# A change to a kernel

A Trainium2 kernel in raw Bass. Each change is traced through the code before it is run; then its result is given, and at the end why.

## The inputs

From the reference program:

~~~python
kernel_name = 'mk_rec_standalone_d1_rec_r8_79e6eb'
_drawn_inputs = setup_inputs
def setup_inputs(seed: int=0):
    np.random.seed(seed)
    _w = jnp.asarray
    def _rec_inputs():
        import jax
        import jax.numpy as jnp
        _rk = jax.random.key(seed)
        r_x = jax.random.randint(jax.random.fold_in(_rk, 1), (1024, 32), 0, 1000, jnp.int32)
        return r_x
    r_x = _rec_inputs()
    def _L0_rec_setup():
        import jax, jax.numpy as jnp
        import numpy as np
        F = 32
        V = 1000
        D = 64
        B = 1024
        P = F * (F - 1) // 2
        IN = F * D + P
        H1, H2, OUT = (1024, 512, 1000)
        key = jax.random.key(seed)
        ks = jax.random.split(key, 8)
        x = jax.random.randint(ks[0], (B, F), 0, V)
        emb_tables = jax.random.normal(ks[1], (F, V, D), dtype=jnp.float32) * 0.05
        W1 = jax.random.normal(ks[2], (IN, H1), dtype=jnp.float32) * (1.0 / np.sqrt(IN))
        b1 = jnp.zeros((H1,), dtype=jnp.float32)
        W2 = jax.random.normal(ks[3], (H1, H2), dtype=jnp.float32) * (1.0 / np.sqrt(H1))
        b2 = jnp.zeros((H2,), dtype=jnp.float32)
        W3 = jax.random.normal(ks[4], (H2, OUT), dtype=jnp.float32) * (1.0 / np.sqrt(H2))
        b3 = jnp.zeros((OUT,), dtype=jnp.float32)
        return {'x': x, 'emb_tables': emb_tables, 'W1': W1, 'b1': b1, 'W2': W2, 'b2': b2, 'W3': W3, 'b3': b3}
    _L0_rec_all = _L0_rec_setup()
    _L0_rec_in = {k: v for k, v in _L0_rec_all.items() if k in ('emb_tables', 'W1', 'b1', 'W2', 'b2', 'W3', 'b3')}
    del _L0_rec_all
    return {'r_x': r_x, 'L0_rec_emb_tables': _L0_rec_in['emb_tables'], 'L0_rec_W1': _L0_rec_in['W1'], 'L0_rec_b1': _L0_rec_in['b1'], 'L0_rec_W2': _L0_rec_in['W2'], 'L0_rec_b2': _L0_rec_in['b2'], 'L0_rec_W3': _L0_rec_in['W3'], 'L0_rec_b3': _L0_rec_in['b3']}
def setup_inputs(seed=0):
    import zlib
    import numpy as np
    out = dict(_drawn_inputs(seed))
    spreads = {'L0_rec_b1': (0.0, 0.384), 'L0_rec_b2': (0.0, 0.312), 'L0_rec_b3': (0.0, 0.1)}
    factors = {'L0_rec_emb_tables': 5.513, 'L0_rec_W1': 5.502}
    for name, (base, spread) in spreads.items():
        noise = np.random.default_rng([zlib.crc32(name.encode()), seed]).standard_normal(out[name].shape)
        drawn = base * np.exp(spread * noise) if base else spread * noise
        out[name] = jnp.asarray(drawn.astype(out[name].dtype))
    for name, factor in factors.items():
        out[name] = (out[name] * factor).astype(out[name].dtype)
    return out
~~~

## The kernel

This version passes the check below. Parts that the changes do not touch are left out, as marked.

~~~python
import concourse.bass as bass
from concourse import mybir
from contextlib import ExitStack
P = 128
B, F, V, D = 1024, 32, 1000, 64
H1, H2, OUT = 1024, 512, 1000
NB = 256
BLOCKS = B // NB
BT = NB // P
KT = F * D // P
GT = 14
LOOKED_UP = ((12, 13, 14, 15),) + ((14, 15),) * (BLOCKS - 1)
GATHERED = tuple((KT - len(tiles)) // 2 for tiles in LOOKED_UP)
VC = 8
HOTS = 2
QB = NB // 4
GROUPS = QB // 16
CROSS = 4
OP = 1024
OT = OP // 8
RAWS = 4
RING = 4
XRING = 16
AHEAD = 3
LOADS_AHEAD = 6
def schedule():
    def emb(n, *tiles):
        for k in tiles:
            yield ("emb", n, k)
    def l2(n, k):
        yield ("l2", n, k)
        if k % 2 == 1:
            yield ("h2", n, k // 2)
    def l3(n, k):
        if n >= 0:
            yield ("l3", n, k)
            yield ("out", n, k)
    def first_block():
        yield ("ones", 0, 0)
        yield ("ones", 0, 1)
        for k in range(4):
            yield ("look", 0, 12 + k)
            yield ("tr", 0, k)
            if k < 3:
                yield ("ones", 0, 2 * k + 2)
            yield from emb(0, 12 + k)
            if k < 3:
                yield ("ones", 0, 2 * k + 3)
            yield from emb(0, k)
        yield ("tr", 0, 4)
        yield from emb(0, 4, 6)
        yield ("tr", 0, 5)
        yield from emb(0, 5)
    def later_block(n):
        yield from emb(n, 14, 0)
        yield ("tr", n, 1)
        yield from emb(n, 1)
        yield ("ones", n, 2)
        yield from l2(n - 1, 0)
        yield ("tr", n, 2)
        yield ("ones", n, 3)
        yield from emb(n, 2)
        yield from l2(n - 1, 1)
        yield ("look", n, 15)
        yield from emb(n, 3)
        yield from l2(n - 1, 2)
        yield ("tr", n, 3)
        yield from emb(n, 4)
        yield from l2(n - 1, 3)
        yield ("tr", n, 4)
        yield from emb(n, 15)
        yield from l3(n - 1, 0)
        yield ("tr", n, 5)
        yield from emb(n, 5)
        yield from l3(n - 1, 1)
        yield ("tr", n, 6)
        yield from emb(n, 6, 7)
    def products(n):
        more = n + 1 < BLOCKS
# ... lines 80 to 99 left out
        for k in range(CROSS):
            yield ("pair", n, k)
        yield ("h1", n)
        yield from l3(n - 1, 3)
    yield from first_block()
    for n in range(BLOCKS):
        if n > 0:
            yield from later_block(n)
# ... lines 108 to 112 left out
def gathers_before_period(n):
    return sum(8 * pairs for pairs in GATHERED[:n]) + 8 + 3 * (n - 1)
def recsys_kernel(nc, x, xt, tables, w1, w2, b2, w3, b3, ident_in, out):
    fp32, fp32r, i32 = mybir.dt.float32, mybir.dt.float32r, mybir.dt.int32
    ALU = mybir.AluOpType
    ACT = mybir.ActivationFunctionType
    ITEMS = list(schedule())
    STEPS = [item for item in ITEMS if item[0] in ("emb", "pair", "l2", "l3", "look")]
    STEP = {item: u for u, item in enumerate(STEPS)}
    SLOTS = [item for item in ITEMS if item[0] in ("tr", "look")]
    SLOT = {item: i for i, item in enumerate(SLOTS)}
    TR = {item: i for i, item in enumerate(item for item in ITEMS if item[0] == "tr")}
    LOOK = {item: i for i, item in enumerate(item for item in ITEMS if item[0] == "look")}
    LOOKED = list(LOOK)
    OUTS = [item for item in ITEMS if item[0] == "out"]
    def used_after(*item):
        return STEP[item] + 1
    def grams_before(*item):
        return sum(o[0] == "gram" for o in ITEMS[:ITEMS.index(item)])
    def slots_before(item):
        return sum(ITEMS.index(slot) < ITEMS.index(item) for slot in SLOTS)
    def outs_before(item):
        return sum(ITEMS.index(o) < ITEMS.index(item) for o in OUTS)
    gd = nc.dram_tensor("gram_scratch", [4 * F, F, QB], fp32, kind="Internal").ap()
    ctx = ExitStack()
    with ctx:
        def sb(name, shape, dt):
            return ctx.enter_context(nc.sbuf_tensor(name, shape, dt))
        def pb(name, shape, dt):
            return ctx.enter_context(nc.psum_tensor(name, shape, dt))
        def sem(name):
            return ctx.enter_context(nc.semaphore(name))
        xi = sb("xi", [P, BLOCKS * BT, F], i32)
        offs = sb("offs", [P, BLOCKS * BT, F], i32)
        idx = sb("idx", [P, BLOCKS * BT, F], i32)
        ident = sb("ident", [P, P], fp32)
        b2s = sb("b2s", [P, H2 // P], fp32)
        b3s = sb("b3s", [OT, OP // OT], fp32)
        warm = sb("warm", [OT, 1], fp32)
        vali = sb("vali", [P, VC], i32)
        vals = sb("vals", [P, VC], fp32)
        xb = sb("xb", [P, 2, 2, NB], i32)
        hot = sb("hot", [P, HOTS, VC, NB], fp32r)
        gap = sb("gap", [P, 256], i32)
        emb = sb("emb", [P, 2, GT, BT, 2 * D], fp32)
# ... lines 158 to 160 left out
        dg = sb("dg", [P, F, QB], fp32)
# ... lines 162 to 164 left out
        h1hi = sb("h1hi", [P, H1 // P, NB], fp32r)
        h1lo = sb("h1lo", [P, H1 // P, NB], fp32r)
        h2f = sb("h2f", [P, H2 // P, NB], fp32)
        h2hi = sb("h2hi", [P, H2 // P, NB], fp32r)
        h2lo = sb("h2lo", [P, H2 // P, NB], fp32r)
        res = sb("res", [OT, 2, 2 * NB], fp32)
        wraw = sb("wraw", [P, RAWS, H1], fp32)
        wsplit = sb("wsplit", [P, RING, 2 * H1], fp32r)
        h1p = pb("h1p", [P, 4, 512], fp32)
        misc = pb("misc", [P, 4, 512], fp32)
        l2p = misc[:, 2:4, :]
        s_const = sem("s_const")
        s_x = sem("s_x")
        s_offs = sem("s_offs")
        s_idx = sem("s_idx")
        s_vali = sem("s_vali")
# ... lines 181 to 188 left out
        s_used = sem("s_used")
        s_t = sem("s_t")
        s_xlo = sem("s_xlo")
        s_xhi = sem("s_xhi")
        s_ztr = sem("s_ztr")
        s_lookhi = sem("s_lookhi")
        s_zlook = sem("s_zlook")
        s_gram = sem("s_gram")
        s_dga = sem("s_dga")
        s_dgv = sem("s_dgv")
        s_gdw = sem("s_gdw")
        s_gc = sem("s_gc")
        s_gcones = sem("s_gcones")
        s_gchi = sem("s_gchi")
        s_gclo = sem("s_gclo")
        s_h1hi = sem("s_h1hi")
        s_h1lo = sem("s_h1lo")
        s_h2f = sem("s_h2f")
        s_h2hi = sem("s_h2hi")
        s_h2lo = sem("s_h2lo")
        s_sig = sem("s_sig")
        s_out = [sem(f"s_out{j}") for j in range(2)]
        block = ctx.enter_context(nc.Block())
        def width(kind):
            return OP if kind == "l3" else H1
        def whi(slot, w=H1):
            return wsplit[:, slot, 0:w]
        def wlo(slot, w=H1):
            return wsplit[:, slot, H1:H1 + w]
        def table_part(slot, half):
            return wsplit[:, slot, :].rearrange("p (g h d) -> p g h d", h=2, d=D)[:, :, half, :]
        def table_raw(u):
            return wraw[:, u % RAWS, :].rearrange("p (g d) -> p g d", d=D)
        def chunk_in_dram(kind, n, k):
            if kind == "emb":
                return w1[k]
            if kind == "pair":
                return w1[KT + k]
            return w2[k] if kind == "l2" else w3[k]
        def two_tiles(m):
            return slice(2 * m, 2 * m + 2)
        def bank_of(*item):
            return misc[:, SLOT[item] % 2, :].rearrange("p (k b) -> p k b", k=2)
        def by_quad(n, m, odd, t):
            half = bank_of("tr", n, m)[D * odd:D * (odd + 1), :, P * t:P * (t + 1)]
            return half.rearrange("d k (c q) -> d c q k", c=4)
        def z_of(m, odd, t):
            at = KT * odd + 2 * m
            return z[D * t:D * (t + 1), :, :, at:at + 2].rearrange("d q c k -> d c q k")
        def quads(half, t):
            return half[:, P * t:P * (t + 1)].rearrange("d (c q) -> d c q", c=4)
        def z_of_tile(k, odd, t):
            return z[D * t:D * (t + 1), :, :, KT * odd + k].rearrange("d q c -> d c q")
        def gram_diagonal(g, c):
            banks = misc[F * c:F * (c + 1), 2 * (g % 2):2 * (g % 2) + 2, :]
            return banks.rearrange("p t (q j) -> p j t q", q=8)[:, F * (c % 2):F * (c % 2 + 1), :, :]
        def dg_of(g, c):
            return dg[F * c:F * (c + 1), :, :].rearrange("p j (t q) -> p j t q", t=BT)[:, :, :, 8 * g:8 * g + 8]
        @block.sync
        def _(sp):
            def load(u):
                if u >= len(STEPS):
                    return
                kind, n, k = STEPS[u]
                if u >= RAWS:
                    sp.wait_ge(s_wlo, u - RAWS + 1)
                if kind == "look":
                    src = bass.AP(tensor=tables.tensor, offset=2 * k * V * D,
                                  ap=[[VC * D, P], [V * D, 2], [1, VC * D]])
                    sp.dma_start(wraw[:, u % RAWS, :].rearrange("p (f e) -> p f e", f=2),
                                 src).then_inc(s_raw[u % RAWS], 16)
                else:
                    sp.dma_start(wraw[:, u % RAWS, 0:width(kind)],
                                 chunk_in_dram(kind, n, k)).then_inc(s_raw[u % RAWS], 16)
            def load_x(i):
                if i >= len(LOOKED):
                    return
                _, n, k = LOOKED[i]
                if i >= 2:
                    sp.wait_ge(s_hot, 2 * (i - 1))
                src = bass.AP(tensor=xt.tensor, offset=2 * k * B + n * NB, ap=[[0, P], [B, 2], [1, NB]])
                sp.dma_start(xb[:, i % 2, :, :], src).then_inc(s_xb[i % 2], 16)
            sp.dma_start(xi[:], x).then_inc(s_x, 16)
            load_x(0)
            load(0)
            load(1)
            sp.dma_start(ident[:], ident_in).then_inc(s_const, 16)
            load_x(1)
            load(2)
            sp.dma_start(b2s[:], b2).then_inc(s_const, 16)
            sp.dma_start(b3s[:], b3).then_inc(s_const, 16)
            for u in range(3, LOADS_AHEAD):
                load(u)
            for kind, n, *k in ITEMS:
# ... lines 283 to 286 left out
                if kind == "gram":
                    if n > 0:
                        sp.wait_ge(s_gc, 128 * n)
                    sp.wait_ge(s_dga, GROUPS * (n + 1))
                    sp.wait_ge(s_dgv, GROUPS * (n + 1))
                    sp.dma_start(gd, dg[:]).then_inc(s_gdw, 16)
                if kind == "move":
                    sp.wait_ge(s_gdw, 16 * (n + 1))
                    if n > 0:
                        sp.wait_ge(s_gclo, n)
                    else:
                        sp.wait_ge(s_gcones, 1)
                    for kk in range(4):
                        for first, rows in ((0, 16), (16, F - 17)):
# ... lines 301 to 303 left out
                            sp.dma_start(gc[at:at + rows, :, :, :].rearrange("i c s q -> i c (s q)"),
                                         src).then_inc(s_gc, 16)
                if kind == "out":
                    j = k[0]
                    sp.wait_ge(s_sig, 4 * n + j + 1)
                    sp.dma_start(out.rearrange("(s p) b -> p s b", p=OT)[:, 2 * j:2 * j + 2, n * NB:(n + 1) * NB],
                                 res[:, j % 2, :].rearrange("p (s b) -> p s b", s=2)).then_inc(s_out[j % 2], 16)
            for j in range(2):
                sp.wait_ge(s_out[j], 32 * BLOCKS)
        @block.gpsimd
        def _(pool):
            nc.gpsimd.iota(offs[:], [[0, BLOCKS * BT], [V, F]], base=0, channel_multiplier=0).then_inc(s_offs, 1)
            nc.gpsimd.iota(vali[:], [[1, VC]], base=0, channel_multiplier=VC).then_inc(s_vali, 1)
            pool.wait_ge(s_vali, 1)
# ... lines 318 to 341 left out
        def _(act):
            def weight_hi(u):
                if u >= len(STEPS):
                    return
                w = width(STEPS[u][0])
                act.wait_ge(s_raw[u % RAWS], 16 * (u // RAWS + 1))
                if u >= RING:
                    act.wait_ge(s_used, u - RING + 1)
                if STEPS[u][0] == "look":
                    nc.scalar.copy(table_part(u % RING, 0), table_raw(u)).then_inc(s_whi, 1)
                else:
                    nc.scalar.copy(whi(u % RING, w), wraw[:, u % RAWS, 0:w]).then_inc(s_whi, 1)
            def transposed_hi(n, m):
                act.wait_ge(s_t, TR["tr", n, m] + 1)
                nc.scalar.copy(xhi[:, two_tiles(m), :], bank_of("tr", n, m)).then_inc(s_xhi, 1)
            def transposed_by_quad(n, m):
                act.wait_ge(s_xlo, SLOT["tr", n, m] + 1)
                for odd in range(2):
                    for t in range(BT):
                        last = nc.scalar.copy(z_of(m, odd, t), by_quad(n, m, odd, t))
                last.then_inc(s_ztr, 1)
            def looked_up_hi(n, k):
                act.wait_ge(s_used, used_after("look", n, k))
                read = bank_of("look", n, k)
                for f in range(2):
                    nc.scalar.copy(xhi[D * f:D * (f + 1), k, :], read[0:D, f, :])
                nc.scalar.copy(xlo[0:D, k, :], read[D:P, 0, :]).then_inc(s_lookhi, 1)
            def gram_copies(n):
                for g in range(GROUPS):
                    act.wait_ge(s_gram, GROUPS * n + g + 1)
                    for c in range(2):
                        last = nc.scalar.copy(dg_of(g, c), gram_diagonal(g, c))
                    last.then_inc(s_dga, 1)
            def pairs_hi(n):
                act.wait_ge(s_gc, 128 * (n + 1))
                if n > 0:
                    act.wait_ge(s_used, used_after("pair", n - 1, CROSS - 1))
                nc.scalar.copy(gchi[:].rearrange("p s (t c q) -> p (s t) c q", t=BT, c=4),
                               gc[:].rearrange("p c s (t q) -> p (s t) c q", t=BT)).then_inc(s_gchi, 1)
            def h1_out(n):
                act.wait_ge(s_used, used_after("pair", n, CROSS - 1))
                for j in range(4):
                    nc.scalar.activation(h1hi[:, 2 * j:2 * j + 2, :], h1p[:, j, :].rearrange("p (i b) -> p i b", i=2),
                                         ACT.Relu).then_inc(s_h1hi, 1)
            def h2_out(n, bank):
                act.wait_ge(s_used, used_after("l2", n, 2 * bank + 1))
                if n > 0:
                    act.wait_ge(s_h2lo, 2 * n)
                for i in range(2):
                    j = 2 * bank + i
                    nc.scalar.activation(h2f[:, j, :], l2p[:, bank, NB * i:NB * (i + 1)], ACT.Relu,
                                         bias=b2s[:, j:j + 1]).then_inc(s_h2f, 1)
            def outputs(n, j):
                act.wait_ge(s_used, used_after("l3", n, j))
                if 2 * n + j // 2 > 0:
                    act.wait_ge(s_out[j % 2], 16 * (2 * n + j // 2))
                for i in range(2):
                    last = nc.scalar.activation(res[:, j % 2, NB * i:NB * (i + 1)],
                                                l2p[0:OT, j % 2, NB * i:NB * (i + 1)], ACT.Sigmoid,
                                                bias=b3s[:, 2 * j + i:2 * j + i + 1])
                last.then_inc(s_sig, 1)
            for u in range(AHEAD):
                weight_hi(u)
            act.wait_ge(s_const, 48)
            nc.scalar.activation(warm[:], b3s[:, 0:1], ACT.Sigmoid)
            to_quads = None
            for kind, n, *k in ITEMS:
                if (kind, n, *k) in STEP:
# ... lines 410 to 418 left out
                if kind == "gram":
                    if n > 0:
                        act.wait_ge(s_gdw, 16 * n)
                    gram_copies(n)
                if kind == "pairs":
                    pairs_hi(n)
                if kind == "h1":
                    h1_out(n)
                if kind == "h2":
                    h2_out(n, k[0])
                if kind == "out":
                    outputs(n, k[0])
        @block.vector
        def _(dve):
            dve.wait_ge(s_x, 16)
            dve.wait_ge(s_offs, 1)
            nc.vector.tensor_tensor(idx[:, 0:BT, :], xi[:, 0:BT, :], offs[:, 0:BT, :], ALU.add).then_inc(s_idx, 1)
            nc.vector.tensor_tensor(idx[:, BT:, :], xi[:, BT:, :], offs[:, BT:, :], ALU.add).then_inc(s_idx, 1)
            def weight_lo(u):
                if u >= len(STEPS):
# ... lines 439 to 451 left out
            def transposed_lo(n, m):
                dve.wait_ge(s_xhi, TR["tr", n, m] + 1)
                nc.vector.tensor_tensor(xlo[:, two_tiles(m), :], bank_of("tr", n, m),
                                        xhi[:, two_tiles(m), :].bitcast(fp32), ALU.subtract).then_inc(s_xlo, 1)
# ... lines 456 to 465 left out
            def gram_copies(n):
                for g in range(GROUPS):
                    dve.wait_ge(s_gram, GROUPS * n + g + 1)
                    for c in range(2, 4):
                        last = nc.vector.tensor_copy(dg_of(g, c), gram_diagonal(g, c))
                    last.then_inc(s_dgv, 1)
            def pairs_lo(n):
                dve.wait_ge(s_gchi, n + 1)
                nc.vector.tensor_tensor(gclo[:].rearrange("p s (t c q) -> p (s t) c q", t=BT, c=4),
                                        gc[:].rearrange("p c s (t q) -> p (s t) c q", t=BT),
                                        gchi[:].bitcast(fp32).rearrange("p s (t c q) -> p (s t) c q", t=BT, c=4),
                                        ALU.subtract).then_inc(s_gclo, 1)
            def split(full, hi, lo, j, full_at, hi_sem, hi_at, lo_sem):
                two = slice(2 * j, 2 * j + 2)
                dve.wait_ge(*full_at)
                nc.vector.tensor_copy(hi[:, two, :], full[:, two, :]).then_inc(hi_sem, 1)
                dve.wait_ge(hi_sem, hi_at)
                nc.vector.tensor_tensor(lo[:, two, :], full[:, two, :], hi[:, two, :].bitcast(fp32),
                                        ALU.subtract).then_inc(lo_sem, 1)
            def h1_split(n):
                if n > 0:
                    dve.wait_ge(s_used, used_after("l2", n - 1, 3))
                for j in range(4):
                    dve.wait_ge(s_h1hi, 4 * n + j + 1)
                    two = slice(2 * j, 2 * j + 2)
                    nc.vector.scalar_tensor_tensor(h1lo[:, two, :], h1p[:, j, :].rearrange("p (i b) -> p i b", i=2), 0.0,
                                                   h1hi[:, two, :].bitcast(fp32), ALU.max,
                                                   ALU.subtract).then_inc(s_h1lo, 1)
            def h2_split(n, j):
                if n > 0:
                    dve.wait_ge(s_used, used_after("l3", n - 1, 3))
                split(h2f, h2hi, h2lo, j, (s_h2f, 4 * n + 2 * j + 2), s_h2hi, 2 * n + j + 1, s_h2lo)
            def compare(h):
                i, f = divmod(h, 2)
                dve.wait_ge(s_xb[i % 2], 16 * (i // 2 + 1))
                if h >= HOTS:
                    dve.wait_ge(s_used, used_after(*LOOKED[(h - HOTS) // 2]))
                for c in range(VC):
                    last = nc.vector.tensor_scalar(hot[:, h % HOTS, c, :], xb[:, i % 2, f, :],
                                                   vals[:, c:c + 1], None, ALU.is_equal)
                last.then_inc(s_hot, 1)
# ... lines 507 to 512 left out
            for kind, n, *k in ITEMS:
# ... lines 514 to 521 left out
                if (kind, n, *k) == ("tr", 0, 4):
                    nc.vector.memset(gc[:], 1.0).then_inc(s_gcones, 1)
                if kind == "gram":
                    if n > 0:
                        dve.wait_ge(s_gdw, 16 * n)
                    gram_copies(n)
                if kind == "pairs":
                    pairs_lo(n)
                if kind == "h1":
                    h1_split(n)
                if kind == "h2":
                    h2_split(n, k[0])
        @block.tensor
        def _(pe):
            def three(dst, slot, cols, hi, lo, start, stop):
                nc.tensor.matmul(dst, whi(slot)[:, cols], hi, start=start, stop=False, skip_group_check=True)
                nc.tensor.matmul(dst, whi(slot)[:, cols], lo, start=False, stop=False, skip_group_check=True)
                return nc.tensor.matmul(dst, wlo(slot)[:, cols], hi, start=False, stop=stop,
                                        skip_group_check=True)
            def slot_free(i, n):
                if i >= 2:
                    pe.wait_ge(*((s_ztr, TR[SLOTS[i - 2]] + 1) if SLOTS[i - 2] in TR else
                                 (s_zlook, LOOK[SLOTS[i - 2]] + 1)))
                if n > 0 and i < slots_before(("gram", n - 1)) + 2:
                    pe.wait_ge(s_dga, GROUPS * n)
                    pe.wait_ge(s_dgv, GROUPS * n)
            def transposes(n, m):
                i = SLOT["tr", n, m]
                if (n, m) == (0, 0):
                    pe.wait_ge(s_const, 48)
                pe.wait_ge(s_emb[n % 2][m], 128 * sum(("tr", b, m) in TR for b in range(n % 2, n + 1, 2)))
                slot_free(i, n)
                for k in range(2):
                    for t in range(BT):
                        last = nc.tensor.transpose(misc[:, i % 2, NB * k + P * t:NB * k + P * (t + 1)],
                                                   emb[:, n % 2, 2 * m + k, t, :], ident[:])
                last.then_inc(s_t, 1)
            def look_up(n, k, slot):
                i, a = SLOT["look", n, k], LOOK["look", n, k]
                slot_free(i, n)
                for f in range(2):
                    pe.wait_ge(s_hot, 2 * a + f + 1)
                    for c in range(VC):
                        last = nc.tensor.matmul(misc[:, i % 2, NB * f:NB * (f + 1)],
                                                wsplit[:, slot, P * (VC * f + c):P * (VC * f + c + 1)],
                                                hot[:, (2 * a + f) % HOTS, c, :], start=(f, c) == (0, 0),
                                                stop=c == VC - 1, skip_group_check=True)
                return last
            def gram(n):
                before = SLOTS[:slots_before(("gram", n))]
                pe.wait_ge(s_ztr, sum(slot in TR for slot in before))
                pe.wait_ge(s_zlook, sum(slot in LOOK for slot in before))
                if n > 0:
                    pe.wait_ge(s_sig, outs_before(("gram", n)))
                for g in range(GROUPS):
                    if g >= 2:
                        pe.wait_ge(s_dga, GROUPS * n + g - 1)
                        pe.wait_ge(s_dgv, GROUPS * n + g - 1)
                    for q in range(8):
                        for h in range(2):
                            for t in range(BT):
                                zq = z[D * t:D * (t + 1), 8 * g + q, 2 * h:2 * h + 2, :].rearrange("d c f -> d (c f)")
                                last = nc.tensor.matmul(misc[D * h:D * (h + 1), 2 * (g % 2) + t, D * q:D * (q + 1)],
                                                        zq, zq, start=True, stop=True)
                    last.then_inc(s_gram, 1)
            def layer1(kind, n, k, slot):
                if kind == "emb":
                    if k in LOOKED_UP[n]:
                        pe.wait_ge(s_xlo, SLOT["look", n, k] + 1)
                    else:
                        pe.wait_ge(s_xlo, SLOT["tr", n, k // 2] + 1)
                    hi, lo = xhi[:, k, :], xlo[:, k, :]
                else:
                    pe.wait_ge(s_gclo, n + 1)
                    hi, lo = gchi[:, k, :], gclo[:, k, :]
                first, final = (kind, k) == ("emb", LOOKED_UP[n][0]), (kind, k) == ("pair", CROSS - 1)
                for j in range(H1 // P):
                    if first and n > 0 and j % 2 == 0:
                        pe.wait_ge(s_h1lo, 4 * (n - 1) + j // 2 + 1)
                    last = three(h1p[:, j // 2, NB * (j % 2):NB * (j % 2 + 1)], slot,
                                 slice(P * j, P * (j + 1)), hi, lo, first and j % 2 == 0, final)
                return last
            def layer2(n, k, slot):
                bank, half = k // 2, k % 2
                if k == 0:
                    if n > 0:
                        pe.wait_ge(s_sig, 4 * n)
                    pe.wait_ge(s_dga, GROUPS * grams_before("l2", n, k))
                    pe.wait_ge(s_dgv, GROUPS * grams_before("l2", n, k))
                for c in range(4):
                    if bank == 0 and c % 2 == 0:
                        pe.wait_ge(s_h1lo, 4 * n + 2 * half + c // 2 + 1)
                    for i in range(2):
                        last = three(l2p[:, bank, NB * i:NB * (i + 1)], slot,
                                     slice(2 * P * c + P * i, 2 * P * c + P * (i + 1)),
                                     h1hi[:, 4 * half + c, :], h1lo[:, 4 * half + c, :],
                                     (half, c, i) == (0, 0, 0), (half, c) == (1, 3))
                return last
            def layer3(n, k, slot):
                if k == 0:
                    pe.wait_ge(s_h2lo, 2 * n + 1)
                if k >= 2:
                    pe.wait_ge(s_sig, 4 * n + k - 1)
                    pe.wait_ge(s_dga, GROUPS * grams_before("l3", n, k))
                    pe.wait_ge(s_dgv, GROUPS * grams_before("l3", n, k))
                for c in range(H2 // P):
                    if (k, c) == (0, 2):
                        pe.wait_ge(s_h2lo, 2 * n + 2)
                    for i in range(2):
                        last = three(l2p[0:OT, k % 2, NB * i:NB * (i + 1)], slot,
                                     slice(2 * OT * c + OT * i, 2 * OT * c + OT * (i + 1)),
                                     h2hi[:, c, :], h2lo[:, c, :], (c, i) == (0, 0), c == 3)
                return last
            for kind, n, *k in ITEMS:
                if kind == "tr":
                    transposes(n, k[0])
                if kind == "gram":
                    gram(n)
                if (kind, n, *k) in STEP:
                    u = STEP[kind, n, k[0]]
                    pe.wait_ge(s_wlo, u + 1)
                    if kind in ("emb", "pair"):
                        last = layer1(kind, n, k[0], u % RING)
# ... lines 645 to 653 left out
    rows = np.full((CROSS, P), -1)
# ... lines 655 to 662 left out
def kernel(r_x, L0_rec_emb_tables, L0_rec_W1, L0_rec_b1, L0_rec_W2, L0_rec_b2, L0_rec_W3, L0_rec_b3):
# ... lines 664 to 668 left out
    rows = pair_rows()
    w_pair = np.zeros((CROSS * P, H1), w1_in.dtype)
    w_pair[rows.ravel() >= 0] = w1_in[rows[rows >= 0]]
    w_pair[F - 1] = np.asarray(L0_rec_b1)
    w1 = np.concatenate([w1_in[:F * D], w_pair]).reshape(KT + CROSS, P, H1)
    w2 = np.asarray(L0_rec_W2).reshape(2, 4, P, 2, 2 * P).transpose(3, 0, 2, 1, 4).reshape(4, P, 8 * P)
    w3_in = np.asarray(L0_rec_W3)
    w3 = np.concatenate([w3_in, np.zeros((H2, OP - OUT), w3_in.dtype)], axis=1).reshape(4, P, 4, 2 * OT).transpose(2, 1, 0, 3).reshape(4, P, 8 * OT)
    arrays = {
        "x": np.asarray(r_x).reshape(BLOCKS * BT, P, F).transpose(1, 0, 2),
        "xt": np.asarray(r_x).T,
        "tables": np.concatenate([np.asarray(L0_rec_emb_tables).reshape(F * V, D), np.zeros((VC * P - V, D), np.float32)]),
        "w1": w1,
        "w2": w2,
        "b2": np.asarray(L0_rec_b2).reshape(H2 // P, P).T,
        "w3": w3,
        "b3": np.concatenate([np.asarray(L0_rec_b3), np.zeros(OP - OUT, np.float32)]).reshape(OP // OT, OT).T,
        "ident": np.eye(P, dtype=np.float32),
    }
    nc = bacc.Bacc("TRN2", target_bir_lowering=False, num_devices=1)
    args = [nc.dram_tensor(k + "_dram", v.shape, mb.dt.from_np(v.dtype), kind="ExternalInput").ap()
            for k, v in arrays.items()]
    out = nc.dram_tensor("out_dram", (OP, B), mb.dt.float32, kind="ExternalOutput").ap()
    recsys_kernel(nc, *args, out)
    r = run_bass_kernel_spmd(nc, [{k + "_dram": np.ascontiguousarray(v) for k, v in arrays.items()}], core_ids=[0])
    return np.ascontiguousarray(np.asarray(r.results[0]["out_dram"])[:OUT].T)
~~~

## The check

Each version is built for the chip and then run in the instruction-level simulator with its race detector on. The run must end, and the outputs must be finite and agree with the reference within bounds. A version can fail by a data race, a semaphore race, a deadlock, NaN or inf, wrong values, a read of memory that it has not written, or a refusal by the build. The simulator fills memory that was never written with NaN and refuses most reads of bytes that still belong to an earlier tile.

## Change 1, to the kernel above

~~~diff
--- before.py
+++ after.py
@@ -16,8 +16,7 @@
 QB = NB // 4
 GROUPS = QB // 16
 CROSS = 4
-OP = 1024
-OT = OP // 8
+HO = OUT // 2
 RAWS = 4
 RING = 4
 XRING = 16
@@ -34,7 +33,8 @@
     def l3(n, k):
         if n >= 0:
             yield ("l3", n, k)
-            yield ("out", n, k)
+            if k % 2 == 1:
+                yield ("out", n, k // 2)
     def first_block():
         yield ("ones", 0, 0)
         yield ("ones", 0, 1)
@@ -52,9 +52,14 @@
         yield ("tr", 0, 5)
         yield from emb(0, 5)
     def later_block(n):
-        yield from emb(n, 14, 0)
+        yield from emb(n, 14)
+        yield ("th", n - 1, 0)
+        yield ("th", n - 1, 1)
+        yield from emb(n, 0)
+        yield ("th", n - 1, 2)
         yield ("tr", n, 1)
         yield from emb(n, 1)
+        yield ("th", n - 1, 3)
         yield ("ones", n, 2)
         yield from l2(n - 1, 0)
         yield ("tr", n, 2)
@@ -100,7 +105,13 @@
         for k in range(CROSS):
             yield ("pair", n, k)
         yield ("h1", n)
+        if not more:
+            yield ("th", n, 0)
+            yield ("th", n, 1)
         yield from l3(n - 1, 3)
+        if not more:
+            yield ("th", n, 2)
+            yield ("th", n, 3)
     yield from first_block()
     for n in range(BLOCKS):
         if n > 0:
@@ -119,10 +130,12 @@
     ITEMS = list(schedule())
     STEPS = [item for item in ITEMS if item[0] in ("emb", "pair", "l2", "l3", "look")]
     STEP = {item: u for u, item in enumerate(STEPS)}
-    SLOTS = [item for item in ITEMS if item[0] in ("tr", "look")]
+    SLOTS = [item for item in ITEMS if item[0] in ("tr", "look", "th")]
     SLOT = {item: i for i, item in enumerate(SLOTS)}
     TR = {item: i for i, item in enumerate(item for item in ITEMS if item[0] == "tr")}
     LOOK = {item: i for i, item in enumerate(item for item in ITEMS if item[0] == "look")}
+    READY = {item: i for i, item in enumerate(item for item in ITEMS if item[0] in ("tr", "look"))}
+    TH = {item: i for i, item in enumerate(item for item in ITEMS if item[0] == "th")}
     LOOKED = list(LOOK)
     OUTS = [item for item in ITEMS if item[0] == "out"]
     def used_after(*item):
@@ -147,8 +160,8 @@
         idx = sb("idx", [P, BLOCKS * BT, F], i32)
         ident = sb("ident", [P, P], fp32)
         b2s = sb("b2s", [P, H2 // P], fp32)
-        b3s = sb("b3s", [OT, OP // OT], fp32)
-        warm = sb("warm", [OT, 1], fp32)
+        b3s = sb("b3s", [P, OUT], fp32)
+        warm = sb("warm", [P, 1], fp32)
         vali = sb("vali", [P, VC], i32)
         vals = sb("vals", [P, VC], fp32)
         xb = sb("xb", [P, 2, 2, NB], i32)
@@ -167,13 +180,15 @@
         h2f = sb("h2f", [P, H2 // P, NB], fp32)
         h2hi = sb("h2hi", [P, H2 // P, NB], fp32r)
         h2lo = sb("h2lo", [P, H2 // P, NB], fp32r)
-        res = sb("res", [OT, 2, 2 * NB], fp32)
+        res = sb("res", [P, 2, HO], fp32)
         wraw = sb("wraw", [P, RAWS, H1], fp32)
         wsplit = sb("wsplit", [P, RING, 2 * H1], fp32r)
         h1p = pb("h1p", [P, 4, 512], fp32)
         misc = pb("misc", [P, 4, 512], fp32)
         l2p = misc[:, 2:4, :]
+        h1s = dg.rearrange("p j q -> p (j q)").rearrange("p (t o) -> p t o", t=BT)
         s_const = sem("s_const")
+        s_b3 = sem("s_b3")
         s_x = sem("s_x")
         s_offs = sem("s_offs")
         s_idx = sem("s_idx")
@@ -201,16 +216,21 @@
         s_gcones = sem("s_gcones")
         s_gchi = sem("s_gchi")
         s_gclo = sem("s_gclo")
+        s_h1p = sem("s_h1p")
+        s_h1s = sem("s_h1s")
+        s_th = sem("s_th")
         s_h1hi = sem("s_h1hi")
         s_h1lo = sem("s_h1lo")
         s_h2f = sem("s_h2f")
         s_h2hi = sem("s_h2hi")
         s_h2lo = sem("s_h2lo")
+        s_l3 = sem("s_l3")
+        s_biased = sem("s_biased")
         s_sig = sem("s_sig")
         s_out = [sem(f"s_out{j}") for j in range(2)]
         block = ctx.enter_context(nc.Block())
         def width(kind):
-            return OP if kind == "l3" else H1
+            return 2 * HO if kind == "l3" else H1
         def whi(slot, w=H1):
             return wsplit[:, slot, 0:w]
         def wlo(slot, w=H1):
@@ -276,7 +296,6 @@
             load_x(1)
             load(2)
             sp.dma_start(b2s[:], b2).then_inc(s_const, 16)
-            sp.dma_start(b3s[:], b3).then_inc(s_const, 16)
             for u in range(3, LOADS_AHEAD):
                 load(u)
             for kind, n, *k in ITEMS:
@@ -290,6 +309,8 @@
                     sp.wait_ge(s_dga, GROUPS * (n + 1))
                     sp.wait_ge(s_dgv, GROUPS * (n + 1))
                     sp.dma_start(gd, dg[:]).then_inc(s_gdw, 16)
+                    if n == 0:
+                        sp.dma_start(b3s[:], bass.AP(tensor=b3.tensor, offset=0, ap=[[0, P], [1, OUT]])).then_inc(s_b3, 16)
                 if kind == "move":
                     sp.wait_ge(s_gdw, 16 * (n + 1))
                     if n > 0:
@@ -304,10 +325,11 @@
                             sp.dma_start(gc[at:at + rows, :, :, :].rearrange("i c s q -> i c (s q)"),
                                          src).then_inc(s_gc, 16)
                 if kind == "out":
-                    j = k[0]
-                    sp.wait_ge(s_sig, 4 * n + j + 1)
-                    sp.dma_start(out.rearrange("(s p) b -> p s b", p=OT)[:, 2 * j:2 * j + 2, n * NB:(n + 1) * NB],
-                                 res[:, j % 2, :].rearrange("p (s b) -> p s b", s=2)).then_inc(s_out[j % 2], 16)
+                    half = k[0]
+                    for t in range(BT):
+                        sp.wait_ge(s_sig, 4 * n + 2 * half + t + 1)
+                        sp.dma_start(out[n * NB + P * t:n * NB + P * (t + 1), HO * half:HO * (half + 1)],
+                                     res[:, t, :]).then_inc(s_out[t], 16)
             for j in range(2):
                 sp.wait_ge(s_out[j], 32 * BLOCKS)
         @block.gpsimd
@@ -355,7 +377,7 @@
                 act.wait_ge(s_t, TR["tr", n, m] + 1)
                 nc.scalar.copy(xhi[:, two_tiles(m), :], bank_of("tr", n, m)).then_inc(s_xhi, 1)
             def transposed_by_quad(n, m):
-                act.wait_ge(s_xlo, SLOT["tr", n, m] + 1)
+                act.wait_ge(s_xlo, READY["tr", n, m] + 1)
                 for odd in range(2):
                     for t in range(BT):
                         last = nc.scalar.copy(z_of(m, odd, t), by_quad(n, m, odd, t))
@@ -379,10 +401,18 @@
                 nc.scalar.copy(gchi[:].rearrange("p s (t c q) -> p (s t) c q", t=BT, c=4),
                                gc[:].rearrange("p c s (t q) -> p (s t) c q", t=BT)).then_inc(s_gchi, 1)
             def h1_out(n):
-                act.wait_ge(s_used, used_after("pair", n, CROSS - 1))
-                for j in range(4):
-                    nc.scalar.activation(h1hi[:, 2 * j:2 * j + 2, :], h1p[:, j, :].rearrange("p (i b) -> p i b", i=2),
-                                         ACT.Relu).then_inc(s_h1hi, 1)
+                act.wait_ge(s_gdw, 16 * (n + 1))
+                for half in range(2):
+                    for t in range(BT):
+                        if (half, t) == (1, BT - 1):
+                            act.wait_ge(s_used, used_after("pair", n, CROSS - 1))
+                        else:
+                            act.wait_ge(s_h1p, 3 * n + 2 * half + t + 1)
+                        nc.scalar.activation(h1s[:, t, 512 * half:512 * (half + 1)], h1p[:, 2 * half + t, :],
+                                             ACT.Relu).then_inc(s_h1s, 1)
+            def h1_hi(n, m):
+                act.wait_ge(s_th, TH["th", n, m] + 1)
+                nc.scalar.copy(h1hi[:, two_tiles(m), :], bank_of("th", n, m)).then_inc(s_h1hi, 1)
             def h2_out(n, bank):
                 act.wait_ge(s_used, used_after("l2", n, 2 * bank + 1))
                 if n > 0:
@@ -391,19 +421,14 @@
                     j = 2 * bank + i
                     nc.scalar.activation(h2f[:, j, :], l2p[:, bank, NB * i:NB * (i + 1)], ACT.Relu,
                                          bias=b2s[:, j:j + 1]).then_inc(s_h2f, 1)
-            def outputs(n, j):
-                act.wait_ge(s_used, used_after("l3", n, j))
-                if 2 * n + j // 2 > 0:
-                    act.wait_ge(s_out[j % 2], 16 * (2 * n + j // 2))
-                for i in range(2):
-                    last = nc.scalar.activation(res[:, j % 2, NB * i:NB * (i + 1)],
-                                                l2p[0:OT, j % 2, NB * i:NB * (i + 1)], ACT.Sigmoid,
-                                                bias=b3s[:, 2 * j + i:2 * j + i + 1])
-                last.then_inc(s_sig, 1)
+            def outputs(n, half):
+                for t in range(BT):
+                    act.wait_ge(s_biased, 4 * n + 2 * half + t + 1)
+                    nc.scalar.activation(res[:, t, :], res[:, t, :], ACT.Sigmoid).then_inc(s_sig, 1)
             for u in range(AHEAD):
                 weight_hi(u)
-            act.wait_ge(s_const, 48)
-            nc.scalar.activation(warm[:], b3s[:, 0:1], ACT.Sigmoid)
+            act.wait_ge(s_const, 32)
+            nc.scalar.activation(warm[:], b2s[:, 0:1], ACT.Sigmoid)
             to_quads = None
             for kind, n, *k in ITEMS:
                 if (kind, n, *k) in STEP:
@@ -424,6 +449,8 @@
                     pairs_hi(n)
                 if kind == "h1":
                     h1_out(n)
+                if kind == "th":
+                    h1_hi(n, k[0])
                 if kind == "h2":
                     h2_out(n, k[0])
                 if kind == "out":
@@ -482,15 +509,22 @@
                 dve.wait_ge(hi_sem, hi_at)
                 nc.vector.tensor_tensor(lo[:, two, :], full[:, two, :], hi[:, two, :].bitcast(fp32),
                                         ALU.subtract).then_inc(lo_sem, 1)
-            def h1_split(n):
-                if n > 0:
-                    dve.wait_ge(s_used, used_after("l2", n - 1, 3))
-                for j in range(4):
-                    dve.wait_ge(s_h1hi, 4 * n + j + 1)
-                    two = slice(2 * j, 2 * j + 2)
-                    nc.vector.scalar_tensor_tensor(h1lo[:, two, :], h1p[:, j, :].rearrange("p (i b) -> p i b", i=2), 0.0,
-                                                   h1hi[:, two, :].bitcast(fp32), ALU.max,
-                                                   ALU.subtract).then_inc(s_h1lo, 1)
+            def h1_lo(n, m):
+                dve.wait_ge(s_h1hi, TH["th", n, m] + 1)
+                nc.vector.tensor_tensor(h1lo[:, two_tiles(m), :], bank_of("th", n, m),
+                                        h1hi[:, two_tiles(m), :].bitcast(fp32), ALU.subtract).then_inc(s_h1lo, 1)
+            def biased(n, half):
+                if (n, half) == (0, 0):
+                    dve.wait_ge(s_b3, 16)
+                for t in range(BT):
+                    if t == 0:
+                        dve.wait_ge(s_l3, 2 * n + half + 1)
+                    else:
+                        dve.wait_ge(s_used, used_after("l3", n, 2 * half + 1))
+                    if 2 * n + half > 0:
+                        dve.wait_ge(s_out[t], 16 * (2 * n + half))
+                    nc.vector.tensor_tensor(res[:, t, :], l2p[:, t, 0:HO], b3s[:, HO * half:HO * (half + 1)],
+                                            ALU.add).then_inc(s_biased, 1)
             def h2_split(n, j):
                 if n > 0:
                     dve.wait_ge(s_used, used_after("l3", n - 1, 3))
@@ -527,8 +561,10 @@
                     gram_copies(n)
                 if kind == "pairs":
                     pairs_lo(n)
-                if kind == "h1":
-                    h1_split(n)
+                if kind == "th":
+                    h1_lo(n, k[0])
+                if kind == "out":
+                    biased(n, k[0])
                 if kind == "h2":
                     h2_split(n, k[0])
         @block.tensor
@@ -538,19 +574,38 @@
                 nc.tensor.matmul(dst, whi(slot)[:, cols], lo, start=False, stop=False, skip_group_check=True)
                 return nc.tensor.matmul(dst, wlo(slot)[:, cols], hi, start=False, stop=stop,
                                         skip_group_check=True)
-            def slot_free(i, n):
+            def by_sample(dst, slot, cols, hi, lo, start, stop):
+                nc.tensor.matmul(dst, hi, whi(slot)[:, cols], start=start, stop=False, skip_group_check=True)
+                nc.tensor.matmul(dst, lo, whi(slot)[:, cols], start=False, stop=False, skip_group_check=True)
+                return nc.tensor.matmul(dst, hi, wlo(slot)[:, cols], start=False, stop=stop, skip_group_check=True)
+            def slot_free(i):
                 if i >= 2:
-                    pe.wait_ge(*((s_ztr, TR[SLOTS[i - 2]] + 1) if SLOTS[i - 2] in TR else
-                                 (s_zlook, LOOK[SLOTS[i - 2]] + 1)))
-                if n > 0 and i < slots_before(("gram", n - 1)) + 2:
-                    pe.wait_ge(s_dga, GROUPS * n)
-                    pe.wait_ge(s_dgv, GROUPS * n)
+                    last = SLOTS[i - 2]
+                    if last in TR:
+                        pe.wait_ge(s_ztr, TR[last] + 1)
+                    elif last in LOOK:
+                        pe.wait_ge(s_zlook, LOOK[last] + 1)
+                    else:
+                        pe.wait_ge(s_h1lo, TH[last] + 1)
+                grams = grams_before(*SLOTS[i])
+                if grams > 0 and i < slots_before(("gram", grams - 1)) + 2:
+                    pe.wait_ge(s_dga, GROUPS * grams)
+                    pe.wait_ge(s_dgv, GROUPS * grams)
+            def results_transposed(n, m):
+                i = SLOT["th", n, m]
+                pe.wait_ge(s_h1s, 4 * n + 2 * (m // 2) + 2)
+                slot_free(i)
+                for k in range(2):
+                    for t in range(BT):
+                        last = nc.tensor.transpose(misc[:, i % 2, NB * k + P * t:NB * k + P * (t + 1)],
+                                                   h1s[:, t, P * (2 * m + k):P * (2 * m + k + 1)], ident[:])
+                last.then_inc(s_th, 1)
             def transposes(n, m):
                 i = SLOT["tr", n, m]
                 if (n, m) == (0, 0):
-                    pe.wait_ge(s_const, 48)
+                    pe.wait_ge(s_const, 32)
                 pe.wait_ge(s_emb[n % 2][m], 128 * sum(("tr", b, m) in TR for b in range(n % 2, n + 1, 2)))
-                slot_free(i, n)
+                slot_free(i)
                 for k in range(2):
                     for t in range(BT):
                         last = nc.tensor.transpose(misc[:, i % 2, NB * k + P * t:NB * k + P * (t + 1)],
@@ -558,7 +613,7 @@
                 last.then_inc(s_t, 1)
             def look_up(n, k, slot):
                 i, a = SLOT["look", n, k], LOOK["look", n, k]
-                slot_free(i, n)
+                slot_free(i)
                 for f in range(2):
                     pe.wait_ge(s_hot, 2 * a + f + 1)
                     for c in range(VC):
@@ -572,7 +627,9 @@
                 pe.wait_ge(s_ztr, sum(slot in TR for slot in before))
                 pe.wait_ge(s_zlook, sum(slot in LOOK for slot in before))
                 if n > 0:
-                    pe.wait_ge(s_sig, outs_before(("gram", n)))
+                    pe.wait_ge(s_h1lo, sum(slot in TH for slot in before))
+                if n > 0:
+                    pe.wait_ge(s_biased, 2 * outs_before(("gram", n)))
                 for g in range(GROUPS):
                     if g >= 2:
                         pe.wait_ge(s_dga, GROUPS * n + g - 1)
@@ -587,25 +644,30 @@
             def layer1(kind, n, k, slot):
                 if kind == "emb":
                     if k in LOOKED_UP[n]:
-                        pe.wait_ge(s_xlo, SLOT["look", n, k] + 1)
+                        pe.wait_ge(s_xlo, READY["look", n, k] + 1)
                     else:
-                        pe.wait_ge(s_xlo, SLOT["tr", n, k // 2] + 1)
+                        pe.wait_ge(s_xlo, READY["tr", n, k // 2] + 1)
                     hi, lo = xhi[:, k, :], xlo[:, k, :]
                 else:
                     pe.wait_ge(s_gclo, n + 1)
                     hi, lo = gchi[:, k, :], gclo[:, k, :]
                 first, final = (kind, k) == ("emb", LOOKED_UP[n][0]), (kind, k) == ("pair", CROSS - 1)
-                for j in range(H1 // P):
-                    if first and n > 0 and j % 2 == 0:
-                        pe.wait_ge(s_h1lo, 4 * (n - 1) + j // 2 + 1)
-                    last = three(h1p[:, j // 2, NB * (j % 2):NB * (j % 2 + 1)], slot,
-                                 slice(P * j, P * (j + 1)), hi, lo, first and j % 2 == 0, final)
+                for half in range(2):
+                    for t in range(BT):
+                        b = 2 * half + t
+                        if first and n > 0:
+                            pe.wait_ge(s_h1s, 4 * (n - 1) + b + 1)
+                        tile = slice(P * t, P * (t + 1))
+                        last = by_sample(h1p[:, b, :], slot, slice(512 * half, 512 * (half + 1)),
+                                         hi[:, tile], lo[:, tile], first, final)
+                        if final and b < 3:
+                            last.then_inc(s_h1p, 1)
                 return last
             def layer2(n, k, slot):
                 bank, half = k // 2, k % 2
                 if k == 0:
                     if n > 0:
-                        pe.wait_ge(s_sig, 4 * n)
+                        pe.wait_ge(s_biased, 4 * n)
                     pe.wait_ge(s_dga, GROUPS * grams_before("l2", n, k))
                     pe.wait_ge(s_dgv, GROUPS * grams_before("l2", n, k))
                 for c in range(4):
@@ -618,23 +680,30 @@
                                      (half, c, i) == (0, 0, 0), (half, c) == (1, 3))
                 return last
             def layer3(n, k, slot):
-                if k == 0:
-                    pe.wait_ge(s_h2lo, 2 * n + 1)
-                if k >= 2:
-                    pe.wait_ge(s_sig, 4 * n + k - 1)
+                half, rows = divmod(k, 2)
+                if half == 0:
+                    pe.wait_ge(s_h2lo, 2 * n + rows + 1)
+                if k == 2:
                     pe.wait_ge(s_dga, GROUPS * grams_before("l3", n, k))
                     pe.wait_ge(s_dgv, GROUPS * grams_before("l3", n, k))
-                for c in range(H2 // P):
-                    if (k, c) == (0, 2):
-                        pe.wait_ge(s_h2lo, 2 * n + 2)
-                    for i in range(2):
-                        last = three(l2p[0:OT, k % 2, NB * i:NB * (i + 1)], slot,
-                                     slice(2 * OT * c + OT * i, 2 * OT * c + OT * (i + 1)),
-                                     h2hi[:, c, :], h2lo[:, c, :], (c, i) == (0, 0), c == 3)
+                for t in range(BT):
+                    if (k, t) == (0, 1):
+                        pe.wait_ge(s_h2f, 4 * n + 4)
+                    if k == 2:
+                        pe.wait_ge(s_biased, 4 * n + t + 1)
+                    tile = slice(P * t, P * (t + 1))
+                    for c in range(2):
+                        last = by_sample(l2p[:, t, 0:HO], slot, slice(HO * c, HO * (c + 1)),
+                                         h2hi[:, 2 * rows + c, tile], h2lo[:, 2 * rows + c, tile],
+                                         (rows, c) == (0, 0), (rows, c) == (1, 1))
+                    if (rows, t) == (1, 0):
+                        last.then_inc(s_l3, 1)
                 return last
             for kind, n, *k in ITEMS:
                 if kind == "tr":
                     transposes(n, k[0])
+                if kind == "th":
+                    results_transposed(n, k[0])
                 if kind == "gram":
                     gram(n)
                 if (kind, n, *k) in STEP:
@@ -672,8 +741,7 @@
     w_pair[F - 1] = np.asarray(L0_rec_b1)
     w1 = np.concatenate([w1_in[:F * D], w_pair]).reshape(KT + CROSS, P, H1)
     w2 = np.asarray(L0_rec_W2).reshape(2, 4, P, 2, 2 * P).transpose(3, 0, 2, 1, 4).reshape(4, P, 8 * P)
-    w3_in = np.asarray(L0_rec_W3)
-    w3 = np.concatenate([w3_in, np.zeros((H2, OP - OUT), w3_in.dtype)], axis=1).reshape(4, P, 4, 2 * OT).transpose(2, 1, 0, 3).reshape(4, P, 8 * OT)
+    w3 = np.asarray(L0_rec_W3).reshape(2, 2, P, 2, HO).transpose(3, 0, 2, 1, 4).reshape(4, P, 2 * HO)
     arrays = {
         "x": np.asarray(r_x).reshape(BLOCKS * BT, P, F).transpose(1, 0, 2),
         "xt": np.asarray(r_x).T,
@@ -682,13 +750,13 @@
         "w2": w2,
         "b2": np.asarray(L0_rec_b2).reshape(H2 // P, P).T,
         "w3": w3,
-        "b3": np.concatenate([np.asarray(L0_rec_b3), np.zeros(OP - OUT, np.float32)]).reshape(OP // OT, OT).T,
+        "b3": np.asarray(L0_rec_b3),
         "ident": np.eye(P, dtype=np.float32),
     }
     nc = bacc.Bacc("TRN2", target_bir_lowering=False, num_devices=1)
     args = [nc.dram_tensor(k + "_dram", v.shape, mb.dt.from_np(v.dtype), kind="ExternalInput").ap()
             for k, v in arrays.items()]
-    out = nc.dram_tensor("out_dram", (OP, B), mb.dt.float32, kind="ExternalOutput").ap()
+    out = nc.dram_tensor("out_dram", (B, OUT), mb.dt.float32, kind="ExternalOutput").ap()
     recsys_kernel(nc, *args, out)
     r = run_bass_kernel_spmd(nc, [{k + "_dram": np.ascontiguousarray(v) for k, v in arrays.items()}], core_ids=[0])
-    return np.ascontiguousarray(np.asarray(r.results[0]["out_dram"])[:OUT].T)
+    return np.asarray(r.results[0]["out_dram"])
~~~

### Trace

1. Hunks in order.
- Constants: OP/OT go, HO=500 arrives.
- `l3` yields `out` after odd k only.
- `later_block` and the last `products` gain `th` items, which join SLOTS. READY and TH are new indices.
- b3s becomes [P,1000], res [P,2,500], warm [P,1]. h1s is a view of dg.
- New semaphores are s_b3, s_h1p, s_h1s, s_th, s_l3, s_biased. s_const now counts two loads.
- SP: b3s loads at gram 0, and out is stored per sample tile.
- ACT: `h1_out` writes h1s, `h1_hi` fills h1hi, and `outputs` works in place on res.
- DVE: `h1_lo` and `biased`.
- PE: `by_sample`, `slot_free(i)`, `results_transposed`, and the gram, layer1, layer2 and layer3 waits.
- Host: w3, b3, out shape.

2. Shapes and layout. dg is 32*64 = 2048 words and h1s is 2*1024 = 2048. `by_sample` uses `hi[:, tile]` (128 columns) as stationary and 512 or 500 columns as moving; both operands are fp32r. The output is one bank of at most 2 KiB. h1p bank b = 2*half+t holds samples of tile t and columns 512*half onward. A transpose of `h1s[:, t, P*(2m+k)...]` lands at `NB*k+P*t`, so `h1hi[:, 2m+k, :]` has hidden units on partitions and samples in order, as layer2's `4*half+c` expects. w3 `reshape(2,2,P,2,HO).transpose(3,0,2,1,4)` gives index k = 2*half+rows and columns HO*c; layer3 reads `h2hi[:, 2*rows+c]`. Values line up. b1 still enters through row F-1 of w_pair.

3. Space. Known: xi, offs, idx 3072; ident 512; b2s 16; b3s 4000; warm, vali, vals 68; xb 4096; hot 16384; gap 1024; emb 28672; dg 8192; h1hi/lo 16384; h2 trio 12288; res 4000; wraw 16384; wsplit 32768. That is 147860. The hidden declarations of xhi, xlo, z, gc, gchi and gclo can be inferred from uses: 16384*3 + 4096*3 = 61440. The total is 209300 bytes. The Trainium skill's SBUF page puts usable space at about 208 KiB, so about 3500 bytes remain; small padding fits.

4. Does h1s collide with dg? `h1_out(n)` waits `s_gdw, 16 * (n + 1)`, and SP issued that DMA only after s_dga and s_dgv, so both writers and the DMA reader are finished. The next writers are `gram_copies(n+1)`, behind s_gram. The last `th(n,3)` stands early in `later_block(n+1)`, while gram n+1 needs tr(n+1,6) later on. The PE's matmuls complete in program order (TensorE page), and gram also waits `s_h1lo` for every earlier th. Closed on both sides.

5. h1p handoff. On k = CROSS-1, banks 0,1,2 each increment s_h1p: values 3n+1..3n+3. ACT waits `3 * n + 2 * half + t + 1` for those and s_used for bank 3. For n=0 the waits are 1,2,3, and for n=3 they are 10,11,12. The returned instruction is the b=3 one, so no instruction gets two increments. Reuse: block n's first emb waits `4 * (n - 1) + b + 1` on s_h1s bank by bank, and ACT is now the only reader. ACT reads bank b while PE writes b+1, different banks.

6. The th slots. m=0,1 wait s_h1s 4n+2 and m=2,3 wait 4n+4, matching the half written. In block 1, after the two prefetched slots, come th0, th1, th2, tr1, th3, tr2. th2 waits h1lo of th0; tr1 waits h1lo of th1; th3 waits th2; tr2 waits ztr of tr1. h1_lo follows h1_hi through s_h1hi, so one wait covers both readers. For the last block th0 and th1 are the first two slots after gram 3, and `i < slots_before(("gram", grams - 1)) + 2` adds the dga/dgv wait of 16.

7. Could ACT deadlock on a postponed `to_quads`? The lines that flush it are left out. In the first block tr1 already sits two slots after tr0, so the flush precedes `transposed_hi` of the next tr. Between the prefetched slots and th0 there are pair, l3 and emb steps. If the flush happens at steps, nothing hangs; the printed lines do not settle it. A small doubt stays open.

8. s_xlo counting. th does not increment s_xlo, and all printed waits moved from SLOT to READY, which counts tr and look alone. looked_up_lo is left out.

9. WAR on h1hi/h1lo: the removed `s_used ... l2 n-1,3` wait. `h1_hi(n,m)` waits s_th, whose transpose is issued after l2(n-1,3) of the previous block, and in-order PE completion carries it. `h1_lo` follows through s_h1hi.

10. Layer 3 banks. k=0,t=0 overwrites misc bank 2: `s_h2lo 2n+1` implies h2f 0 and 1 were read out. t=1 waits `s_h2f, 4 * n + 4`, so bank 3 is read. k=1 waits h2lo 2n+2 and accumulates with no start. k=2 waits s_biased 4n+1, then 4n+2, before start clears each bank. k=3 adds. Would a gram between k=2 and k=3 spoil the partial sum? l3(n-1,2) lies in left-out schedule lines; the k=2 gram wait fits a gram before it, but the position cannot be confirmed. Between 0 and 1 only slots in banks 0 and 1 occur.

11. Output chain. s_l3 rises once on k=1 and once on k=3 at t=0: 2n+half+1. DVE reads bank 2 while PE writes bank 3; t=1 waits s_used. s_biased reaches 4n+4 per block; gram waits `2 * outs_before` and layer2 waits 4n. res[t] reuse waits s_out[t] 16*(2n+half), which also covers the sigmoid because the store waited for s_sig. Final 32*4 = 128 equals 8 stores of 16.

12. Constants. s_const receives ident and b2s: 32, as ACT and PE wait. warm reads b2s, loaded. b3s is broadcast over P with step 0 on the source and waited once by DVE before the first `biased`. It is issued after gram 0, ahead of any out, so no cycle.

13. Queue cycles. At the last block, PE runs th0, th1, l3(2,3), th2, th3; ACT and DVE follow the same ITEMS order, with weights three steps ahead. SP at `out` waits s_sig after the later loads are issued. None closes a cycle.

14. Weighing: no printed line shows a fault. The riskiest new access is ACT writing h1s over dg, closed by `act.wait_ge(s_gdw, 16 * (n + 1))` and, for the way back, by s_gram behind the transposes. The remaining risk is the unseen flush and gram position. The forecast is a pass.

Verdict before the run: it passes the check (chance of passing: 82 in 100).

### Result

The version passed the check. It also gave the right result on a Trainium2 chip.

## Why change 1 passed

A near version deadlocked:

~~~text
DeadlockException: Deadlock detected!
simulate(): machine quiescent with 19 timeline(s) still parked — deadlock:
  Core 0: ACT waits for DVE, DVE waits for ACT.
  Core 0: ACT is stuck at I-1483 (TensorCopy, kernel.py:382): s_xlo (Sem133) is 13 and must be
~~~

From that version to this one:

~~~diff
--- before.py
+++ after.py
@@ -135,4 +135,5 @@
     TR = {item: i for i, item in enumerate(item for item in ITEMS if item[0] == "tr")}
     LOOK = {item: i for i, item in enumerate(item for item in ITEMS if item[0] == "look")}
+    READY = {item: i for i, item in enumerate(item for item in ITEMS if item[0] in ("tr", "look"))}
     TH = {item: i for i, item in enumerate(item for item in ITEMS if item[0] == "th")}
     LOOKED = list(LOOK)
@@ -377,5 +378,5 @@
                 nc.scalar.copy(xhi[:, two_tiles(m), :], bank_of("tr", n, m)).then_inc(s_xhi, 1)
             def transposed_by_quad(n, m):
-                act.wait_ge(s_xlo, SLOT["tr", n, m] + 1)
+                act.wait_ge(s_xlo, READY["tr", n, m] + 1)
                 for odd in range(2):
                     for t in range(BT):
@@ -644,7 +645,7 @@
                 if kind == "emb":
                     if k in LOOKED_UP[n]:
-                        pe.wait_ge(s_xlo, SLOT["look", n, k] + 1)
+                        pe.wait_ge(s_xlo, READY["look", n, k] + 1)
                     else:
-                        pe.wait_ge(s_xlo, SLOT["tr", n, k // 2] + 1)
+                        pe.wait_ge(s_xlo, READY["tr", n, k // 2] + 1)
                     hi, lo = xhi[:, k, :], xlo[:, k, :]
                 else:
~~~

The near version broke at the s_xlo count. Adding `"th"` to SLOTS makes SLOT number th, tr and look together, while a th raises s_h1lo (`h1_lo`), not s_xlo. The fixed version counts s_xlo waits with READY, built from tr and look only.

The arithmetic matches the message. Block 0 has 6 tr and 4 look, so 10. If the left-out part of `products` prefetches look 14 and tr 0 of block 1, as `later_block` implies, s_xlo is 12. Then th 0, 1, 2 precede `("tr", 1, 1)`. Its SLOT is 15, so `SLOT["tr", n, m] + 1` asks for 16. Its own `transposed_lo` raises s_xlo only to 13, the value in the message. READY is 12, and asks for 13. The message cuts off the required value, and names a TensorCopy on ACT at line 382. By the line numbers of the diff, the wait in `transposed_by_quad` is line 379 of the near version and its copy is line 382. ACT then cannot serve the later s_xhi or s_h1hi that DVE awaits, which is the reported cycle. The PE waits in `layer1` were inflated likewise.

The rule, from the code: a wait value must count only the items that increment its semaphore. In the kernel before the change SLOTS held just tr and look, so SLOT was that count. The fixed version also passed on a chip.

The trace in hindsight. The forecast was right. Step 8 decided it, but in two lines: it saw that th never raises s_xlo, without running the 13 against 16. Step 6 gave the slot order from which that follows.

Step 3 rests on a guess: z has 32*4*32 = 4096 elements per partition by its uses, so its 16384 bytes need a 4-byte dtype, which is not printed. Step 7 (the `to_quads` flush) and step 10 (the gram's place between `l3` items) rested on left-out lines. The pass settles that the build had space, that the flush did not hang, and that the outputs agreed.

To carry over. When a new kind of item joins a list whose index also serves as a semaphore count, check each wait built from that index against the items that really increment that semaphore, running the numbers at the first old item after a new one.
